# A change to a kernel

A Trainium2 kernel in raw Bass. Each change is traced through the code before it is run; then its result is given, and at the end why.

## The inputs

The reference program's inputs, by name, type and shape:

~~~text
L0_attn_q_x: float32 [8, 512, 256]
L0_attn_ln1_w: float32 [256]
L0_attn_ln1_b: float32 [256]
L0_attn_wq: float32 [256, 256]
L0_attn_bq: float32 [256]
L0_attn_wk: float32 [256, 256]
L0_attn_bk: float32 [256]
L0_attn_wv: float32 [256, 256]
L0_attn_bv: float32 [256]
L0_attn_wo: float32 [256, 256]
L0_attn_bo: float32 [256]
L0_attn_ln2_w: float32 [256]
L0_attn_ln2_b: float32 [256]
L0_attn_fc_w: float32 [256, 1024]
L0_attn_fc_b: float32 [1024]
L0_attn_proj_w: float32 [1024, 256]
L0_attn_proj_b: float32 [256]
L0_ffn_w_switch: float32 [256, 8]
L0_ffn_b_switch: float32 [8]
L0_ffn_w1: float32 [8, 256, 1024]
L0_ffn_b1: float32 [8, 1024]
L0_ffn_w2: float32 [8, 1024, 256]
L0_ffn_b2: float32 [8, 256]
~~~

## The kernel

This version passes the check below. Parts that the changes do not touch are left out, as marked.

~~~python
from collections import namedtuple
from contextlib import ExitStack
import concourse.bass as bass
from concourse import mybir
F32 = mybir.dt.float32
F32R = mybir.dt.float32r
BF16 = mybir.dt.bfloat16
I32 = mybir.dt.int32
ALU = mybir.AluOpType
ACT = mybir.ActivationFunctionType
AX = mybir.AxisListType.X
P = 128
# ... lines 13 to 16 left out
ExpertBufs = namedtuple("ExpertBufs", "table slot token scale rows unit stat mean_var rstd xts h fin hs")
ExpertSems = namedtuple("ExpertSems", "table token rows stat root unit turned xt xtl up relu down fin sent "
                                      "got1 got2 high1 low1 hlow")
Experts = namedtuple("Experts", "slots source target first end raw w1s w2s buf sem split w2p")
def build(nc, x_in, ln1_w, ln1_b, wq, bq, wk, bk, wv, bv, wo, bo, ln2_w, ln2_b,
          fc_w, fc_b, proj_w, proj_b, w_switch, b_switch, w1, b1, w2, b2, out):
    B, N, D = x_in.shape
    T = B * N
    NT = T // P
    NG = NT // GROUP
# ... lines 27 to 31 left out
    E = b_switch.shape[0]
    CAP = int(CAP_FACTOR * T / E)
    SLOTS = E * CAP
    ST = CAP // P
    EH = w1.shape[2]
    KE = EH // P
    PAIRS = KE // 2
# ... lines 39 to 43 left out
    assert KD == 2 and HEADS * HD == D and KE % 2 == 0 and ST == 2
# ... lines 45 to 47 left out
    mid_rows = nc.dram_tensor("mid_rows", [T, D], F32).ap()
    late_rows = nc.dram_tensor("late_rows", [T, D], F32).ap()
    qkv_rows = nc.dram_tensor("qkv_rows", [3, T, D], F32).ap()
    with ExitStack() as ctx:
        def sem(name):
            return ctx.enter_context(nc.semaphore(name))
        def sems(name, n):
            return [sem(f"{name}{i}") for i in range(n)]
        def tile(stack, name, shape, dt=F32):
            return stack.enter_context(nc.sbuf_tensor(name, shape, dt))
# ... lines 58 to 61 left out
        bank = [ctx.enter_context(nc.psum_tensor(f"bank{i}", [P, 512], F32)) for i in range(8)]
# ... lines 63 to 75 left out
        col_rows = E * KE + KM + 4 * KD
        cols = tile(ctx, "cols", [P, col_rows])
        C_FCB = E * KE
        C_LN = C_FCB + KM
        BO, PB = 0, D
        PROJ, BIASES = 3, 5 + E
        bias_rows = tile(ctx, "bias_rows", [P, (BIASES - PROJ) * D], F32R)
# ... lines 83 to 100 left out
        s_bias_split = sem("bias_split")
# ... lines 102 to 126 left out
        one = {f: sem(f"experts_{f}") for f in ("table", "token", "stat", "root", "unit", "turned", "xt", "xtl",
                                                "up", "relu", "down", "fin", "high1", "low1", "hlow")}
        ROWS_AHEAD = 4
        expert_sems = ExpertSems(
            rows=[sems(f"experts_rows{b}", ST) for b in range(ROWS_AHEAD)], sent=sems("experts_sent", 4),
            got1=sems("experts_got1", PAIRS), got2=sems("experts_got2", PAIRS), **one)
        def weight_buffers(stack, name):
            raw = tile(stack, f"{name}_raw", [P, KD, EH])
            w2s = tiles(stack, f"{name}_w2", 2, [P, KE, D])
            w1s = [tiles(stack, f"{name}_w1{b}", 2, [P, KD, EH], F32R) for b in range(2)]
            return raw, w1s, w2s
        def experts(stack, name, second, slots, source, target):
            raw, w1s, w2s = weight_buffers(stack, name)
# ... lines 140 to 146 left out
            buf = ExpertBufs(
                table=table, slot=slot, scale=scale,
                token=tile(stack, f"{n}_token", [P, E * ST], I32),
                rows=tiles(stack, f"{n}_rows", ROWS_AHEAD, [P, ST, D]),
# ... lines 151 to 156 left out
                fin=tiles(stack, f"{n}_fin", 4, [P, D]), hs=hs)
            return Experts(slots, source, target, second * E, (second + 1) * E, raw, w1s, w2s, buf, expert_sems, split, w2p)
# ... lines 159 to 161 left out
        def relus_made(u, whole):
            x, j = divmod(u, PAIRS)
            split = max(x - E, 0) * SPLIT + (min(j + whole, SPLIT) if x >= E else 0)
            return 2 * (u + 1) + split
        with ExitStack() as phase:
            x_all = tile(phase, "x_all", [P, NT, D])
            tile(phase, "below_values", [P, 2, SETS, 32])
            xa = experts(phase, "a", 0, None, x_rows, mid_rows)
# ... lines 170 to 177 left out
            xt_a = [rows[:, s].rearrange("p (k t) -> p k t", k=KD) for rows in xa.buf.rows
# ... lines 179 to 299 left out
        def issue_keys(engine, n, t):
            i, rows = n % 2, slice(n * P, (n + 1) * P)
            engine.dma_start(keys[i][t * HEADS:(t + 1) * HEADS, :, t * HD:(t + 1) * HD],
                             qkv_rows[1, rows, :].rearrange(
                                 "(s t) (h d) -> t h s d", t=8, h=HEADS)[t]).then_inc(s_kvin[i], 16)
        def issue_queries(engine, n, t):
            i, rows = n % 2, slice(n * P, (n + 1) * P)
            engine.dma_start(queries[i][t * HD:(t + 1) * HD, :, t * HEADS:(t + 1) * HEADS],
                             qkv_rows[0, rows, :].rearrange(
                                 "(s t) (d h) -> t d s h", t=8, d=HD)[t]).then_inc(s_qin[i], 16)
        def set_of(i, j):
            return 4 * j + i
        pieces = [
            (qkv_w, KD, [(wq, 0, D), (wk, D, D), (wv, 2 * D, D)]),
            (o_w, KD, [(wo, 0, D)]),
            (up_w, KD, [(fc_w, 0, HID)]),
            (down_w, KM, [(proj_w, 0, D)]),
        ]
        chunks = [(i, k, c) for i, (_, n, parts) in enumerate(pieces) for k in range(n)
                  for c in range(0, parts[-1][1] + parts[-1][2], D)]
        LATE = 6
        LN_OF = {2: 2}
        def ln_column(i, k):
            return cols[:, C_LN + i * KD + k:C_LN + i * KD + k + 1]
        FOLD = 4
        SHIFTED = 3 * KD
        last_row = small_a[:, 0:4].rearrange("p a t -> p (a t)")
        shift_of = [bank[6][:, 0:D], bank[6][:, D:2 * D], bank[7][:, 0:D]]
        def chunks_through(i):
            return sum(c[0] <= i for c in chunks)
        def piece_view(i):
            _, n, parts = pieces[i]
            return piece_raw[i % 2][:, 0:n * (parts[-1][1] + parts[-1][2])].rearrange("p (k n) -> p k n", k=n)
        def piece_loaded(i):
            return s_piece[i % 2], 16 * sum(len(pieces[j][2]) for j in range(i % 2, i + 1, 2))
        def piece_cut(i, w, k, c, given):
            cut = w[:, k, c:c + D]
# ... lines 337 to 342 stand in the diff
            def load_weights(x, ex, c):
                a, b = c * 2 * P, (c + 1) * 2 * P
                if x > ex.first:
                    sp.wait_ge(ex.sem.low1, parts_made(x - 1, c, False))
                sp.dma_start(ex.raw[:, :, a:b],
                             w1[x - ex.first, :, a:b].rearrange("(k p) n -> p k n", p=P)).then_inc(ex.sem.got1[c], 16)
                if x >= ex.first + 2:
                    sp.wait_ge(ex.sem.down, (x - 2) * PAIRS + c + 1)
                if x > ex.first and c < ex.split:
                    sp.wait_ge(ex.sem.high1, parts_made(x - 1, c, True))
                sp.dma_start(ex.w2s[x % 2][:, 2 * c:2 * c + 2],
                             w2[x - ex.first, a:b].rearrange("(k p) n -> p k n", p=P)).then_inc(ex.sem.got2[c], 16)
            def store_passed(n):
                sp.wait_ge(s_bmade, n + 2)
                sp.dma_start(out_rows[n * P:(n + 2) * P, :].rearrange("(t p) d -> p t d", p=P),
                             pass_b[:, n % GROUP:n % GROUP + 2]).then_inc(s_bstored[n // 2 % 2], 16)
            def store_in_place(n):
                g, first = n // GROUP, n % (2 * GROUP)
                sp.wait_ge(s_bplace, n - PASSED_IN_STEPS + 2)
                sp.dma_start(out_rows[n * P:(n + 2) * P, :].rearrange("(t p) d -> p t d", p=P),
                             x2[:, first:first + 2]).then_inc(s_bstored[n // 2 % 2], 16)
            def load_x(g):
                sp.dma_start(x_all[:, g * GROUP:(g + 1) * GROUP],
                             x_rows[g * GT:(g + 1) * GT, :].rearrange("(t p) d -> p t d", p=P)).then_inc(
                    s_x[GROUP + g - 1], 16)
            def store_quad(g):
                sp.wait_ge(s_amade, (g + 1) * GROUP)
                sp.dma_start(mid_rows[g * GT:(g + 1) * GT, :].rearrange("(t p) d -> p t d", p=P),
                             x_all[:, g * GROUP:(g + 1) * GROUP]).then_inc(s_astored, 16)
            for n in range(GROUP):
# ... lines 373 to 380 left out
            col_parts = [(b1.rearrange("e (m p) -> (e m) p", p=P), E * KE),
# ... lines 382 to 390 left out
            for c in range(PAIRS):
                load_weights(0, xa, c)
            for g in range(NG):
                if g == NG - 2:
                    sp.wait_ge(s_bias_split, 5)
                    sp.wait_ge(s_pool_const, 10)
                    for i, part in enumerate(bias_parts):
                        sp.dma_start(f32(bias_rows[i:i + 1, :]).rearrange("o (b d) -> o b d", b=BIASES - PROJ),
                                     f32(part[PROJ:BIASES, :])).then_inc(s_bias_rows, 16)
                    for c in range(PAIRS):
                        load_weights(1, xa, c)
                store_quad(g)
            def read_table(ex):
                sp.dma_start(ex.buf.table[:], ex.slots.rearrange("(c p) r -> p c r", p=P)).then_inc(ex.sem.table, 16)
# ... lines 405 to 412 left out
            for u in range(E * PAIRS):
                x, j = divmod(u, PAIRS)
                if x + 2 < E:
                    load_weights(x + 2, xa, j)
# ... lines 417 to 420 left out
                elif LATE <= u < LATE + len(chunks):
# ... lines 422 to 424 left out
                if u == LATE + SHIFTED:
                    sp.wait_ge(s_bias_split, 10)
# ... lines 427 to 434 left out
            def store_grids(n):
                i, rows = n % 2, slice(n * P, (n + 1) * P)
                sp.wait_ge(s_feat, n + 1)
                sp.wait_ge(s_val, n + 1)
                sp.dma_start(qkv_rows[:, rows, :].rearrange("c p d -> p c d"),
                             feats[i][:].rearrange("p (c d) -> p c d", c=3)).then_inc(s_grid[i], 16)
            def load_keys(n):
                i, rows = n % 2, slice(n * P, (n + 1) * P)
# ... lines 443 to 447 left out
                sp.dma_start(values[i][:, :, 0:HD], qkv_rows[2, rows, :].rearrange(
# ... lines 449 to 461 left out
            for i in range(4):
                sp.wait_ge(xa.sem.sent[i], 16 * (E * ST // 4))
            sp.wait_ge(xa.sem.down, E * PAIRS)
# ... lines 465 to 500 left out
        def _(pool):
# ... lines 502 to 541 left out
            def load_rows(x, ex):
                buf, token = ex.buf.rows[x % ROWS_AHEAD], ex.buf.token
                if x >= ex.first + ROWS_AHEAD:
                    pool.wait_ge(ex.sem.fin, (x - ROWS_AHEAD + 1) * ST)
                for s in range(ST):
                    c = (x - ex.first) * ST + s
                    if c == 0:
                        pool.wait_ge(ex.sem.token, ex.end // E)
                    pool.indirect_dma_start(
                        buf[:, s], None, ex.source,
                        bass.IndirectOffsetOnAxis(ap=token[:, c:c + 1], axis=0)).then_inc(ex.sem.rows[x % ROWS_AHEAD][s], 16)
            def root_rows(x, ex):
                mv, rs = ex.buf.mean_var[x % 2], ex.buf.rstd[x % 2]
# ... lines 555 to 560 left out
            def send_rows(x, ex):
# ... lines 562 to 566 left out
                for s in range(ST):
                    c = x * ST + s
                    pool.wait_ge(ex.sem.fin, c + 1)
                    pool.indirect_dma_start(
                        ex.target, bass.IndirectOffsetOnAxis(ap=ex.buf.slot[:, c - ex.first * ST], axis=0),
                        ex.buf.fin[c % 4][:], None, bounds_check=T - 1,
                        oob_is_err=False).then_inc(ex.sem.sent[c % 4], 16)
            def run_experts(ex, between=None):
# ... lines 575 to 577 left out
                for x in range(ex.first + 2, ex.first + ROWS_AHEAD):
                    load_rows(x, ex)
                for u in range(ex.first * PAIRS, ex.end * PAIRS + 2):
                    x, j = divmod(u, PAIRS)
                    if j == 0 and x + 1 < ex.end:
                        root_rows(x + 1, ex)
                    if u >= ex.first * PAIRS + 2:
                        px, pj = divmod(u - 2, PAIRS)
                        if pj == PAIRS - 1:
                            send_rows(px, ex)
                            if px + ROWS_AHEAD < ex.end:
                                load_rows(px + ROWS_AHEAD, ex)
                            if between:
                                between(px)
# ... lines 592 to 597 left out
            def pass_factors(b):
                these = slice(b * BATCH, (b + 1) * BATCH)
# ... lines 600 to 607 left out
            for g in range(NG):
                roots_a(g)
                if g == 2:
                    pool.memset(f32(bias_rows[:]), 0.0).then_inc(s_pool_const, 1)
# ... lines 612 to 620 left out
            run_experts(xa, clear_grids)
# ... lines 622 to 639 left out
            for i in range(4):
                pool.wait_ge(xa.sem.sent[i], 16 * (E * ST // 4))
            pool.wait_ge(xa.sem.down, E * PAIRS)
            pool.wait_ge(s_wlow, len(chunks))
            pool.wait_ge(s_folded, 2)
            for s in range(MID_STEPS):
                g_up, j_up = divmod(s - 10, GROUP)
                if 0 <= g_up < NG:
                    low_hidden(g_up, 2 * j_up)
# ... lines 649 to 666 left out
                if 0 <= g_up < NG:
                    low_hidden(g_up, 2 * j_up + 1)
# ... lines 669 to 681 left out
        def _(act):
# ... lines 683 to 701 left out
            def high_weights(x, ex, c):
                cut = (slice(None), slice(None), slice(c * 2 * P, (c + 1) * 2 * P))
# ... lines 704 to 707 left out
                if c < ex.split:
                    act.wait_ge(ex.sem.got2[c], 16 * (x + 1))
                    if x >= ex.first + 2:
                        act.wait_ge(ex.sem.down, (x - 2) * PAIRS + c + 1)
                    act.copy(ex.w2p[0][x % 2][:, 2 * c:2 * c + 2], ex.w2s[x % 2][:, 2 * c:2 * c + 2]).then_inc(ex.sem.high1, 1)
            def turn_rows(x, ex):
# ... lines 714 to 717 left out
                act.copy(ex.buf.xts[x % 2][0][:], src).then_inc(ex.sem.xt, 1)
            def relus(x, j, ex):
                u = x * PAIRS + j
                dst = bank[u % 2]
                for i in range(2):
                    m = (x - ex.first) * KE + 2 * j + i
# ... lines 724 to 726 left out
                    if i == 0 and u >= ex.first * PAIRS + 4:
                        act.wait_ge(ex.sem.down, u - 3)
                    act.activation(ex.buf.h[u % 4][:, i], dst[:, i * CAP:(i + 1) * CAP], ACT.Relu,
                                   bias=bias).then_inc(ex.sem.relu, 1)
                if j < ex.split:
                    act.wait_ge(ex.sem.relu, relus_made(u, False))
                    act.copy(ex.buf.hs[0][j][:], ex.buf.h[u % 4][:]).then_inc(ex.sem.relu, 1)
            def run_experts(ex, between=None):
                turn_rows(ex.first, ex)
                for u in range(ex.first * PAIRS, ex.end * PAIRS + 2):
                    x, j = divmod(u, PAIRS)
                    if x < ex.end:
                        relus(x, j, ex)
                        if j == 2 and x + 1 < ex.end:
                            turn_rows(x + 1, ex)
                    if x + 1 < ex.end:
                        high_weights(x + 1, ex, j)
                    if x < ex.end and between:
# ... lines 745 to 755 left out
            def soften_a(b):
                these = slice(b * BATCH, (b + 1) * BATCH)
# ... lines 758 to 775 left out
            for c in range(PAIRS):
                high_weights(0, xa, c)
# ... lines 778 to 795 left out
            run_experts(xa, middle_weights)
# ... lines 797 to 841 left out
            for i in range(4):
                act.wait_ge(xa.sem.sent[i], 16 * (E * ST // 4))
            act.wait_ge(s_wlow, len(chunks))
            act.wait_ge(s_folded, 2)
            for s in range(MID_STEPS):
# ... lines 847 to 850 left out
                g_up, j_up = divmod(s - 10, GROUP)
                if 0 <= g_up < NG:
                    gelus(g_up, 2 * j_up)
# ... lines 854 to 886 left out
                if 0 <= g_up < NG:
                    gelus(g_up, 2 * j_up + 1)
# ... lines 889 to 908 left out
        def _(dve):
# ... lines 910 to 979 left out
            def late(g):
                first = g * GROUP - LATE_FROM
                return slice(first, first + GROUP)
# ... lines 983 to 1033 left out
            def tokens_b():
# ... lines 1035 to 1039 left out
                dve.tensor_tensor(found_b[:, 0], found_b[:, 0], xb.buf.table[:, :, 0], ALU.add).then_inc(s_bpos, 1)
                dve.wait_ge(s_bpos, 6)
                dve.tensor_scalar(xb.buf.token[:], found_b[:, 0], 1.0, 0.0, ALU.subtract, ALU.max).then_inc(xb.sem.token, 1)
            def slots_b():
# ... lines 1044 to 1048 left out
                dve.scalar_tensor_tensor(out=xb.buf.slot[:, :, 0], in0=found_b[:, 0], scalar=-1.0, in1=found_b[:, 1],
                                         op0=ALU.add, op1=ALU.add).then_inc(s_bpos, 1)
                dve.tensor_tensor(xb.buf.scale[:, :, 0], found_b[:, 2], xb.buf.table[:, :, 1], ALU.add).then_inc(s_bpos, 1)
# ... lines 1052 to 1060 left out
            def low_weights(x, ex, c):
                high, low = ex.w1s[x % 2]
                cut = (slice(None), slice(None), slice(c * 2 * P, (c + 1) * 2 * P))
                dve.wait_ge(ex.sem.high1, parts_made(x, c, False))
                dve.tensor_tensor(low[cut], ex.raw[cut], f32(high[cut]), ALU.subtract).then_inc(ex.sem.low1, 1)
                if c < ex.split:
                    pair = slice(2 * c, 2 * c + 2)
                    dve.wait_ge(ex.sem.high1, parts_made(x, c, True))
                    dve.tensor_tensor(ex.w2p[1][x % 2][:, pair], ex.w2s[x % 2][:, pair], f32(ex.w2p[0][x % 2][:, pair]),
                                      ALU.subtract).then_inc(ex.sem.low1, 1)
            def low_hidden(u, ex):
                j = u % PAIRS
                dve.wait_ge(ex.sem.relu, relus_made(u, True))
                dve.tensor_tensor(ex.buf.hs[1][j][:], ex.buf.h[u % 4][:], f32(ex.buf.hs[0][j][:]),
                                  ALU.subtract).then_inc(ex.sem.hlow, 1)
            def norm_rows(x, ex, meanwhile=None):
                buf, unit = ex.buf.rows[x % ROWS_AHEAD], ex.buf.unit[x % 2]
                st, mv, rs = ex.buf.stat[x % 2], ex.buf.mean_var[x % 2], ex.buf.rstd[x % 2]
                for s in range(ST):
                    dve.wait_ge(ex.sem.rows[x % ROWS_AHEAD][s], 16 * (x // ROWS_AHEAD + 1))
                    dve.bn_stats(st[:, s], buf[:, s]).then_inc(ex.sem.stat, 1)
                    if s == 0 and meanwhile:
                        meanwhile(0, PAIRS // 2)
                for s in range(ST):
                    dve.wait_ge(ex.sem.stat, 2 * ST * x + s + 1)
                    dve.bn_aggr(mv[:, s], st[:, s]).then_inc(ex.sem.stat, 1)
                for s in range(ST):
                    if s == 0:
                        dve.wait_ge(ex.sem.root, 2 * (x + 1))
                    if s == 0 and x >= ex.first + 2:
                        dve.wait_ge(ex.sem.turned, x - 1)
                    dve.tensor_scalar(unit[:, s], buf[:, s], mv[:, s, 0:1], rs[:, s:s + 1], ALU.subtract,
                                      ALU.mult).then_inc(ex.sem.unit, 1)
                if meanwhile:
                    meanwhile(PAIRS // 2, PAIRS)
            def low_rows(x, ex):
                hi, lo = ex.buf.xts[x % 2]
                dve.wait_ge(ex.sem.xt, x + 1)
# ... lines 1099 to 1112 stand in the diff
                if ex.slots is None:
                    dve.wait_ge(s_atab, 3)
                    dve.tensor_scalar(ex.buf.token[:], ex.buf.slot[:, :, 0], T - 1, None, ALU.min).then_inc(ex.sem.token, 1)
                    dve.tensor_reduce(scale_a, found[:, :, 2:PARTS], AX, ALU.add).then_inc(s_atab, 1)
                    middle_biases()
                    dve.wait_ge(s_atab, 4)
                norm_rows(ex.first, ex, meanwhile)
                low_rows(ex.first, ex)
                for u in range(ex.first * PAIRS, ex.end * PAIRS + 2):
                    x, j = divmod(u, PAIRS)
                    if u > ex.first * PAIRS and (u - 1) // PAIRS < ex.end and (u - 1) % PAIRS < ex.split:
                        low_hidden(u - 1, ex)
                    if x < ex.end:
                        if j == 0 and x + 1 < ex.end:
                            norm_rows(x + 1, ex)
                        if j == 2 and x + 1 < ex.end:
                            low_rows(x + 1, ex)
                    if u >= ex.first * PAIRS + 2:
                        px, pj = divmod(u - 2, PAIRS)
                        if pj == PAIRS - 1:
                            finish(px, ex)
                    if x + 1 < ex.end:
                        low_weights(x + 1, ex, j)
                    if x < ex.end and between:
                        between(u)
            dve.memset(ones_bf[:], 1.0).then_inc(s_dve_const, 1)
            dve.memset(f32(ones_two[:]), 0.0).then_inc(s_dve_const, 1)
            dve.memset(centred[:], 0.0).then_inc(s_centred, 1)
            dve.memset(mean_mat[:], 1.0 / D).then_inc(s_centred, 1)
            dve.memset(seen_a[:, 0], 0.0).then_inc(s_aseen, 1)
            wide = [P, BATCH, E]
            def stats_a(g):
                for n in range(g * GROUP, (g + 1) * GROUP):
                    if g == 0:
                        dve.wait_ge(s_x[n], 16)
                    elif n % GROUP == 0:
# ... lines 1149 to 1153 left out
            def choose_a(b):
                these, step = slice(b * BATCH, (b + 1) * BATCH), 7 * b
# ... lines 1156 to 1184 left out
            def factors_a(b):
                these, step = slice(b * BATCH, (b + 1) * BATCH), 11 * b
# ... lines 1187 to 1212 left out
            def marks_a(b):
                these, step = slice(b * BATCH, (b + 1) * BATCH), 11 * b
# ... lines 1215 to 1226 left out
            def middle_biases():
# ... lines 1228 to 1231 left out
                dve.tensor_copy(high[:], bias_raw[:]).then_inc(s_bias_split, 1)
                dve.wait_ge(s_bias_split, 1)
                dve.tensor_tensor(low[:], bias_raw[:], f32(high[:]), ALU.subtract).then_inc(s_bias_split, 1)
                dve.wait_ge(s_bias_split, 2)
                dve.tensor_copy(high_q, by_dim).then_inc(s_bias_split, 1)
                dve.wait_ge(s_bias_split, 3)
                dve.tensor_tensor(low_q, by_dim, f32(high_q), ALU.subtract).then_inc(s_bias_split, 1)
                dve.tensor_copy(bias_q[:], bias_raw[0:3, :]).then_inc(s_bias_split, 1)
# ... lines 1240 to 1263 left out
            slot_a, scale_a = xa.buf.slot[:, :, 0], xa.buf.scale[:, :, 0]
# ... lines 1265 to 1271 left out
            def middle_weights(u):
# ... lines 1273 to 1296 left out
                if u == FOLD + 2:
# ... lines 1298 to 1301 left out
                    dve.tensor_tensor(bias_q[:], bank[5][0:3, 0:D], bias_q[:], ALU.add).then_inc(s_bias_split, 1)
                    dve.wait_ge(s_bias_split, 6)
                    dve.tensor_copy(high[:], bias_q[:]).then_inc(s_bias_split, 1)
                    dve.wait_ge(s_bias_split, 7)
                    dve.tensor_tensor(low[:], bias_q[:], f32(high[:]), ALU.subtract).then_inc(s_bias_split, 1)
                    dve.wait_ge(s_bias_split, 8)
                    dve.tensor_copy(high_q, by_dim).then_inc(s_bias_split, 1)
                    dve.wait_ge(s_bias_split, 9)
                    dve.tensor_tensor(low_q, by_dim, f32(high_q), ALU.subtract).then_inc(s_bias_split, 1)
            def while_rows_come(a, b):
                for c in range(a, b):
                    low_weights(0, xa, c)
            run_experts(xa, middle_weights, while_rows_come)
# ... lines 1315 to 1356 left out
            for i in range(4):
                dve.wait_ge(xa.sem.sent[i], 16 * (E * ST // 4))
            dve.wait_ge(xa.sem.down, E * PAIRS)
# ... lines 1360 to 1454 left out
        def _(pe):
            def mm(dst, left, right, start=False, stop=False):
                return pe.matmul(dst, left, right, start=start, stop=stop, skip_group_check=True)
            def product(dst, left, right, first, last):
                (lh, ll), (rh, rl) = left, right
                mm(dst, lh, rh, start=first)
                mm(dst, lh, rl)
                return mm(dst, ll, rh, stop=last)
            def add_bias(dst, rows, first):
                mm(dst, ones_two[:, 0:P], rows, start=first)
            def turn(dst, src, start=True, stop=True):
                return pe.matmul(dst, src, ident[:], is_transpose=True, start=start, stop=stop, skip_group_check=True)
            def idle_products(count):
                for _ in range(count):
                    mm(bank[5][:], ones_bf[:], upto[:].unsqueeze(1).broadcast_to([P, 4, P]), True, True)
# ... lines 1470 to 1474 left out
            def logits(g, dst):
                pe.wait_ge(s_bfeat, (g + 1) * GROUP)
                for k in range(KD):
                    for i in range(GROUP):
                        last = mm(dst[32 * i:32 * i + 32, 0:P], centred[:, k], feat[i][:, k], k == 0, k == KD - 1)
# ... lines 1480 to 1483 left out
            def count(g, dst):
# ... lines 1485 to 1487 left out
                mm(dst, upto[:], hot[:], start=True)
                for j in range(GROUP - 1):
                    mm(dst[:, j + 1:], ones_bf[:], hot[:, j:j + 1].broadcast_to([P, GROUP - 1 - j, E]))
                pe.wait_ge(s_bseen, 2 * g + 1)
                mm(dst, ones_bf[:], seen_sum[:, g % 2:g % 2 + 1].broadcast_to([P, GROUP, E]), stop=True).then_inc(s_bcount, 1)
            def slot_numbers(g):
                sums = bank[B_DOWN][:, 0:E * ST * 2].rearrange("p (e s f) -> p s e f", s=ST, f=2)
                for n in range(g * GROUP, (g + 1) * GROUP):
                    i = n - LATE_FROM
                    pe.wait_ge(s_bmark, i + 1 + i // GROUP + 1)
                    for s in range(ST):
                        last = mm(sums[:, s], mark_b[i][:, s * P:(s + 1) * P], left_number[:, i], i == 0 and s == 0,
                                  n == NT - 1)
                last.then_inc(s_bslot, 1)
            def slot_factors(g):
                sums = bank[B_DOWN + 1][:, 0:E * ST * 3].rearrange("p (e s f) -> p s e f", s=ST, f=3)
                pe.wait_ge(s_blate, 9 * (g - (NG - 2)) + 9)
                for n in range(g * GROUP, (g + 1) * GROUP):
                    i = n - LATE_FROM
                    for s in range(ST):
                        last = mm(sums[:, s], mark_b[i][:, s * P:(s + 1) * P], left_factor[:, i], i == 0 and s == 0,
                                  n == NT - 1)
                last.then_inc(s_bslot, 1)
            def turn_rows(x, ex):
                dst, unit = bank[4], ex.buf.unit[x % 2]
                pe.wait_ge(ex.sem.unit, ST * (x + 1))
                if x > ex.first:
                    pe.wait_ge(ex.sem.xtl, x)
                for k in range(KD):
                    for s in range(ST):
                        last = turn(dst[:, k * CAP + s * P:k * CAP + (s + 1) * P], unit[:, s, k * P:(k + 1) * P])
                last.then_inc(ex.sem.turned, 1)
            def up(x, j, ex):
                u = x * PAIRS + j
                dst = bank[u % 2]
                hi, lo = ex.w1s[x % 2]
                xh, xl = ex.buf.xts[x % 2]
                if j == 0:
                    pe.wait_ge(ex.sem.xtl, x + 1)
                pe.wait_ge(ex.sem.low1, parts_made(x, j, False))
                if u >= ex.first * PAIRS + 2:
                    pe.wait_ge(ex.sem.relu, relus_made(u - 2, False))
                for i in range(2):
                    m = 2 * j + i
                    for k in range(KD):
                        last = product(dst[:, i * CAP:(i + 1) * CAP],
                                       (hi[:, k, m * P:(m + 1) * P], lo[:, k, m * P:(m + 1) * P]),
                                       (xh[:, k], xl[:, k]), k == 0, k == KD - 1)
# ... lines 1536 to 1552 stand in the diff
                else:
                    pe.wait_ge(ex.sem.relu, relus_made(u, True))
                    pe.wait_ge(ex.sem.got2[j], 16 * (x + 1))
# ... lines 1556 to 1568 stand in the diff
                turn_rows(ex.first, ex)
                for u in range(ex.first * PAIRS, ex.end * PAIRS + 2):
                    x, j = divmod(u, PAIRS)
                    if x < ex.end:
                        up(x, j, ex)
                        if j == 2 and x + 1 < ex.end:
# ... lines 1575 to 1581 stand in the diff
                g = n // GROUP
                pe.wait_ge(*((s_x[n], 16) if g == 0 else (s_x[GROUP + g - 1], 16)))
                if n >= 3:
                    pe.wait_ge(s_axt, n - 2)
                for k in range(KD):
                    last = turn(bank[n % 3][:, k * P:(k + 1) * P], x_all[:, n, k * P:(k + 1) * P])
                last.then_inc(s_aturn, 1)
            def logits_a(g):
                pe.wait_ge(s_axt, (g + 1) * GROUP)
                if g == 0:
                    pe.wait_ge(s_centred, 3)
                else:
                    pe.wait_ge(s_alge, g)
                for k in range(KD):
                    for i in range(GROUP):
                        last = mm(bank[4][32 * i:32 * i + 32, 0:P], centred[:, k], xt_a[(g * GROUP + i) % 8][:, k],
                                  k == 0, k == KD - 1)
                last.then_inc(s_alog, 1)
            def turn_logits(g):
                pe.wait_ge(s_alge, g + 1)
                turn(bank[5 - 2 * (g * GROUP // BATCH)][:, g % 4 * P:(g % 4 + 1) * P], lgt_a[g % 2][:]).then_inc(s_alt, 1)
            def count_a(b):
                dst, b0 = bank[6][:, 0:BATCH * E].rearrange("p (t e) -> p t e", t=BATCH), b * BATCH
                pe.wait_ge(s_apick, 7 * (b + 1))
                pe.wait_ge(s_aseen, 2 * b + 1)
                if b >= 1:
                    pe.wait_ge(s_adisp, 11 * (b - 1) + 10)
                mm(dst, upto[:], hot_a[:, b0:b0 + BATCH], start=True)
                for j in range(BATCH - 1):
                    mm(dst[:, j + 1:], ones_bf[:], hot_a[:, b0 + j:b0 + j + 1].broadcast_to([P, BATCH - 1 - j, E]))
                mm(dst, ones_bf[:], seen_a[:, b:b + 1].broadcast_to([P, BATCH, E]), stop=True).then_inc(s_acount, 1)
            def slot_tokens(b):
                sums = bank[7][:, 0:E * ST * PARTS].rearrange("p (e s f) -> p s e f", s=ST, f=PARTS)
                pe.wait_ge(s_adisp, 11 * b + 9)
                for n in range(b * BATCH, (b + 1) * BATCH):
                    pe.wait_ge(s_amark, n + 1)
                    for s in range(ST):
                        last = mm(sums[:, s], mark_a[n % MARKS][:, s * P:(s + 1) * P], left_a[:, n], n == 0 and s == 0,
# ... lines 1620 to 1622 left out
            for g in range(NG + 2):
# ... lines 1624 to 1626 left out
                if g == 0:
# ... lines 1628 to 1630 left out
                    for k in range(KD):
                        last = mm(bank[7][:, 0:E], mean_mat[:], switch_w[:, k], k == 0, k == KD - 1)
# ... lines 1633 to 1645 left out
            def fold_ln1(u):
                if u == FOLD:
# ... lines 1648 to 1651 left out
                    mm(bank[6][:, 0:2 * D], last_row, piece_view(0)[:, KD - 1, 0:2 * D], True, True)
                    mm(bank[7][:, 0:D], last_row, piece_view(0)[:, KD - 1, 2 * D:3 * D], True, True)
                    for i in range(3):
                        for k in range(KD):
                            last = mm(bank[5][0:3, 0:D], fold_q[:, i, k], piece_view(0)[:, k, i * D:(i + 1) * D],
                                      i == k == 0, i == 2 and k == KD - 1)
                    last.then_inc(s_folded, 1)
            run_experts(xa, fold_ln1)
            pe.wait_ge(*piece_loaded(2))
            for m in range(KM):
                for k in range(KD):
                    last = mm(bank[B_DOWN][:, m:m + 1], piece_view(2)[:, k, m * P:(m + 1) * P], ln_column(3, k),
                              m == k == 0, m == KM - 1 and k == KD - 1)
            last.then_inc(s_folded, 1)
            def sum_kv(n):
# ... lines 1667 to 1669 left out
                for i in range(4):
                    for j in range(4):
                        last = mm(bank[B_ATT][32 * j:32 * j + 32, i * P:(i + 1) * P], values[n % 2][:, set_of(i, j)],
# ... lines 1673 to 1679 left out
            def sum_att(n):
                pe.wait_ge(s_kv, n + 1)
                pe.wait_ge(s_qin[n % 2], 16 * 8 * (n // 2 + 1))
                for i in range(4):
                    for j in range(4):
                        last = mm(bank[B_ATT][32 * j:32 * j + 32, i * P:(i + 1) * P], kv[:, i, 32 * j:32 * j + 32],
# ... lines 1686 to 1692 left out
            def up_mid(g, m):
                b, u = B_QK if g == STAGED and m % 2 else B_UP, g * KM + m
                if m == 0:
                    pe.wait_ge(s_hnl, (g + 1) * GROUP)
                if u == 0:
                    pe.wait_ge(s_fcb, 1)
                if b == B_QK and m == 1:
                    pe.wait_ge(s_feat, NT)
                elif b == B_QK or g == STAGED and m >= 2:
                    pe.wait_ge(s_hid, 2 * (u - 1))
                elif u >= 1:
                    pe.wait_ge(s_hid, 2 * u)
                for k in range(KD):
                    last = product(bank[b][:], (up_w[0][:, k, m * P:(m + 1) * P], up_w[1][:, k, m * P:(m + 1) * P]),
                                   (hnts[0][g % 2][:, k], hnts[1][g % 2][:, k]), k == 0, k == KD - 1)
                last.then_inc(s_up, 1)
            def down_mid(g, m):
                u = g * KM + m
                if m == 0 and g >= 1:
                    pe.wait_ge(s_x2, g * GROUP)
                for t in range(GROUP):
                    dst = bank[B_DOWN + t // 2][:, (t % 2) * D:(t % 2 + 1) * D]
                    if m == 0:
                        add_bias(dst, bias_rows[:, PB:PB + D], t % 2 == 0)
                    if t == 0:
                        pe.wait_ge(s_hidl, u + 1)
                    last = product(dst, (hids[0][u % 3][:, t * P:(t + 1) * P], hids[1][u % 3][:, t * P:(t + 1) * P]),
                                   (down_w[0][:, m], down_w[1][:, m]), False, m == KM - 1)
                last.then_inc(s_down, 1)
            def project(n):
                dst = bank[B_V][:, 0:D]
                pe.wait_ge(s_ol, n + 1)
                add_bias(dst, bias_rows[:, BO:BO + D], True)
                for k in range(KD):
                    last = product(dst, (ots[0][n % 2][:, k * P:(k + 1) * P], ots[1][n % 2][:, k * P:(k + 1) * P]),
                                   (o_w[0][:, k], o_w[1][:, k]), False, k == KD - 1)
                last.then_inc(s_wo, 1)
            def qkv(n, v_free):
                hi, lo = xnts[0][n % 2], xnts[1][n % 2]
                pe.wait_ge(s_xnl, n + 1)
                for b, c0, w, done in ((B_QK, 0, 2 * D, s_qk), (B_V, 2 * D, D, s_vv)):
                    dst = bank[b][:, 0:w]
                    if b == B_QK and n >= 1:
                        pe.wait_ge(s_feat, n)
                    if b == B_V and v_free:
                        pe.wait_ge(*v_free)
                    for k in range(KD):
# ... lines 1740 to 1745 stand in the diff
            idle_products(6)
            pe.wait_ge(s_bias_rows, 64)
            pe.wait_ge(s_wlow, len(chunks))
            IDLE_QKV, IDLE_KEYS = {2: 3, 3: 5, 4: 9}, {5: 6, 7: 4}
            turn_free = None
            v_free = None
            kv_free = None
# ... lines 1753 to 1758 stand in the diff
                    pe.wait_ge(s_zn, n + 2)
                    if turn_free:
                        pe.wait_ge(*turn_free)
                    for k in range(KD):
# ... lines 1763 to 1770 stand in the diff
                    logits(g, bank[B_V])
                    v_free = (s_blge, g + 1)
                idle_products(IDLE_QKV.get(s, 0))
                idle_products(IDLE_KEYS.get(s, 0))
                if s == 4:
                    qkv(s - 2, v_free)
                    v_free = (s_val, s - 1)
                if at(s, 4) is not None:
                    sum_kv(s - 4)
                if at(s, 5) is not None:
# ... lines 1781 to 1791 stand in the diff
                    turn_kv(s - 4)
                    kv_free = (s_kv, s - 3)
                for n in turned_at(s, 0):
                    pe.wait_ge(*turn_free)
                    turned(n, bank[B_TURN])
                    turn_free = (s_bfeat, n + 1)
                if at(s, 5) is not None:
# ... lines 1799 to 1804 stand in the diff
                    pe.wait_ge(s_hn, n + 1)
                    if turn_free:
                        pe.wait_ge(*turn_free)
                    for k in range(KD):
# ... lines 1809 to 1816 stand in the diff
                    turn_logits_b(g, bank[B_V])
                    v_free = (s_bpick, 7 * g + 1)
                if at(s, 4) is not None:
                    sum_att(s - 4)
                for n in turned_at(s, 1):
                    pe.wait_ge(*kv_free)
                    turned(n, bank[B_KV])
                    kv_free = (s_bfeat, n + 1)
                g = routed(s, 1)
                if g is not None and g < NG - 2:
                    pe.wait_ge(*kv_free)
                    count(g, bank[B_KV])
                    kv_free = (s_bdisp, 9 * g + 1)
                if 0 <= g_up < NG:
                    down_mid(g_up, 2 * j_up)
                if g == NG - 2:
                    pe.wait_ge(*kv_free)
                    count(g, bank[B_KV])
                    kv_free = (s_bpos, 1)
            g = NG - 1
            pe.wait_ge(*turn_free)
            pe.wait_ge(*v_free)
            pe.wait_ge(*kv_free)
            pe.wait_ge(s_att, 4 * NT)
            pe.wait_ge(s_hid, 2 * NG * KM)
            for n in range(g * GROUP, NT):
                turned(n, bank[(B_TURN, B_V, B_ATT, B_QK)[n % GROUP]])
            logits(g, bank[B_KV])
            turn_logits_b(g, bank[B_UP])
            slot_numbers(g - 1)
            count(g, bank[B_KV])
# ... lines 1848 to 1874 left out
~~~

## The check

Each version is built for the chip and then run in the instruction-level simulator with its race detector on. The run must end, and the outputs must be finite and agree with the reference within bounds. A version can fail by a data race, a semaphore race, a deadlock, NaN or inf, wrong values, a read of memory that it has not written, or a refusal by the build. The simulator fills memory that was never written with NaN and refuses most reads of bytes that still belong to an earlier tile.

## Change 1, to the kernel above

~~~diff
--- before.py
+++ after.py
@@ -337,6 +337,10 @@
             if i == 0 and c == 0:
                 return cut.rearrange("p (h d) -> p d h", h=HEADS) if given else cut.rearrange("p (d h) -> p d h", d=HD)
             return cut
+        def out_bank(x, s, ex):
+            if x == ex.end - 1 and s == 1:
+                return bank[5][:, 0:D]
+            return bank[2 + x % 2][:, s * D:(s + 1) * D]
         block = ctx.enter_context(nc.Block())
         @block.sync
         def _(sp):
@@ -1099,14 +1103,16 @@
                 dve.tensor_tensor(lo[:], bank[4][:].rearrange("p (k c) -> p k c", k=KD), f32(hi[:]),
                                   ALU.subtract).then_inc(ex.sem.xtl, 1)
             def finish(x, ex):
-                dst, buf = bank[2 + x % 2], ex.buf.rows[x % ROWS_AHEAD]
+                buf = ex.buf.rows[x % ROWS_AHEAD]
                 for s in range(ST):
                     c = x * ST + s
-                    if s == 0:
+                    if x == ex.end - 1:
+                        dve.wait_ge(ex.sem.down, (x + 1) * PAIRS - 1 + s)
+                    elif s == 0:
                         dve.wait_ge(ex.sem.down, (x + 1) * PAIRS)
                     if c >= ex.first * ST + 4:
                         dve.wait_ge(ex.sem.sent[c % 4], 16 * (c // 4))
-                    dve.scalar_tensor_tensor(out=ex.buf.fin[c % 4][:], in0=dst[:, s * D:(s + 1) * D],
+                    dve.scalar_tensor_tensor(out=ex.buf.fin[c % 4][:], in0=out_bank(x, s, ex),
                                              scalar=ex.buf.scale[:, c - ex.first * ST], in1=buf[:, s], op0=ALU.mult,
                                              op1=ALU.add).then_inc(ex.sem.fin, 1)
             def run_experts(ex, between=None, meanwhile=None):
@@ -1536,17 +1542,19 @@
                 last.then_inc(ex.sem.up, 1)
             def down(x, j, ex):
                 u = x * PAIRS + j
-                dst = bank[2 + x % 2]
                 h, w = ex.buf.h[u % 4], ex.w2s[x % 2]
                 if j == 0:
                     if x >= ex.first + 2:
                         pe.wait_ge(ex.sem.fin, ST * (x - 1))
+                    if x == E - 1:
+                        pe.wait_ge(s_bias_split, 6)
                     if x == 0:
                         pe.wait_ge(s_bias_rows, 32)
                         pe.wait_ge(s_pool_const, 10)
                         pe.wait_ge(s_dve_const, 6)
                     for s in range(ST):
-                        add_bias(dst[:, s * D:(s + 1) * D], bias_rows[:, (2 + x - ex.first) * D:(3 + x - ex.first) * D], s == 0)
+                        add_bias(out_bank(x, s, ex), bias_rows[:, (2 + x - ex.first) * D:(3 + x - ex.first) * D],
+                                 s == 0 or x == ex.end - 1)
                 if j < ex.split:
                     pe.wait_ge(ex.sem.low1, parts_made(x, j, True))
                     pe.wait_ge(ex.sem.hlow, (x - ex.first) * ex.split + j + 1)
@@ -1556,13 +1564,23 @@
                 for i in range(2):
                     m = 2 * j + i
                     for s in range(ST):
-                        out, rows = dst[:, s * D:(s + 1) * D], slice(s * P, (s + 1) * P)
+                        out, rows = out_bank(x, s, ex), slice(s * P, (s + 1) * P)
                         if j < ex.split:
                             last = product(out, (ex.buf.hs[0][j][:, i, rows], ex.buf.hs[1][j][:, i, rows]),
                                            (ex.w2p[0][x % 2][:, m], ex.w2p[1][x % 2][:, m]), False, m == KE - 1)
                         else:
                             last = mm(out, h[:, i, rows], w[:, m], stop=m == KE - 1)
                 last.then_inc(ex.sem.down, 1)
+            def down_last(x, ex):
+                pairs = (PAIRS - 2, PAIRS - 1)
+                for j in pairs:
+                    pe.wait_ge(ex.sem.relu, relus_made(x * PAIRS + j, True))
+                    pe.wait_ge(ex.sem.got2[j], 16 * (x + 1))
+                for s in range(ST):
+                    for m in range(2 * pairs[0], KE):
+                        last = mm(out_bank(x, s, ex), ex.buf.h[(x * PAIRS + m // 2) % 4][:, m % 2, s * P:(s + 1) * P],
+                                  ex.w2s[x % 2][:, m], stop=m == KE - 1)
+                    last.then_inc(ex.sem.down, 1)
             def run_experts(ex, between=None):
                 pe.wait_ge(ex.sem.token, ex.end // E)
                 idle_products(23 if ex.slots else 31)
@@ -1575,7 +1593,10 @@
                             turn_rows(x + 1, ex)
                     if u >= ex.first * PAIRS + 2:
                         px, pj = divmod(u - 2, PAIRS)
-                        down(px, pj, ex)
+                        if px < ex.end - 1 or pj < PAIRS - 2:
+                            down(px, pj, ex)
+                        elif pj == PAIRS - 1:
+                            down_last(px, ex)
                     if between:
                         between(u)
             def turn_x(n):
@@ -1740,6 +1761,7 @@
                         last = product(dst, (hi[:, k], lo[:, k]),
                                        (qkv_w[0][:, k, c0:c0 + w], qkv_w[1][:, k, c0:c0 + w]), k == 0, k == KD - 1)
                     last.then_inc(done, 1)
+            pe.wait_ge(xa.sem.fin, E * ST)
             idle_products(8)
             for i in range(4):
                 pe.wait_ge(xa.sem.sent[i], 16 * (E * ST // 4))
@@ -1753,6 +1775,8 @@
             for s in range(MID_STEPS):
                 g_up, j_up = divmod(s - 10, GROUP)
                 g_down, j_down = divmod(s - 11, GROUP)
+                if 0 <= g_up < NG:
+                    up_mid(g_up, 2 * j_up)
                 n = at(s, 2)
                 if n is not None:
                     dst = bank[B_TURN]
@@ -1763,8 +1787,6 @@
                         last = turn(dst[:, k * P:(k + 1) * P], zn[:, k * P:(k + 1) * P])
                     last.then_inc(s_znt, 1)
                     turn_free = (s_xnl, n + 1)
-                if 0 <= g_up < NG:
-                    up_mid(g_up, 2 * j_up)
                 g = routed(s, 0)
                 if g is not None:
                     pe.wait_ge(*v_free)
@@ -1781,11 +1803,11 @@
                     pe.wait_ge(*kv_free)
                     turn_o(s - 5)
                     kv_free = (s_ol, s - 4)
+                if 0 <= g_down < NG:
+                    down_mid(g_down, 2 * j_down + 1)
                 if at(s, 2) is not None and s != 4:
                     qkv(s - 2, v_free)
                     v_free = (s_val, s - 1)
-                if 0 <= g_down < NG:
-                    down_mid(g_down, 2 * j_down + 1)
                 if at(s, 4) is not None:
                     if kv_free:
                         pe.wait_ge(*kv_free)
@@ -1799,6 +1821,8 @@
                     pe.wait_ge(*v_free)
                     project(s - 5)
                     v_free = (s_xo, s - 4)
+                if 0 <= g_up < NG:
+                    up_mid(g_up, 2 * j_up + 1)
                 n = at(s, 6)
                 if n is not None:
                     dst = bank[B_TURN]
@@ -1809,8 +1833,6 @@
                         last = turn(dst[:, k * P:(k + 1) * P], hn[:, k * P:(k + 1) * P])
                     last.then_inc(s_hnt, 1)
                     turn_free = (s_hnl, n + 1)
-                if 0 <= g_up < NG:
-                    up_mid(g_up, 2 * j_up + 1)
                 g = routed(s, 0)
                 if g is not None:
                     pe.wait_ge(*v_free)
~~~

### Trace

1. Diff in order.
 - `out_bank`: the last expert's `s == 1` output moves to `bank[5][:, 0:D]`; all others stay in `bank[2 + x % 2]`.
 - `finish`: for the last expert, waits `down` at (x+1)·PAIRS − 1 + s.
 - `down`: new PE wait `s_bias_split` 6 at `x == E - 1`; bias start flag also set for `s == 1` of the last expert.
 - `down_last`: pairs PAIRS−2 and PAIRS−1 run together, s outermost, one `down` increment per s.
 - PE `run_experts`: skips pair PAIRS−2 of the last expert, then calls `down_last`.
 - New wait `xa.sem.fin` E·ST before `idle_products(8)`.
 - Mid loop: even `up_mid` before the zn turn, odd `down_mid` before `qkv`, odd `up_mid` before the hn turn.

2. `down` counts. An ordinary expert adds PAIRS. The last adds one each for j = 0..PAIRS−3, giving E·PAIRS−2 in xa, then two from `down_last`: E·PAIRS−1 after s = 0 and E·PAIRS after s = 1. `finish` for x = E−1 waits E·PAIRS−1+0 and then E·PAIRS; expert E−2 still waits (E−1)·PAIRS. ST == 2 is asserted, so the total agrees with `wait_ge(xa.sem.down, E * PAIRS)` on the other engines. xb starts from E·PAIRS and ends at 2·E·PAIRS in the same way. PE alone increments it, and matmuls complete in program order according to the Trainium skill's TensorE page.

3. Could holding back pair PAIRS−2 block a producer? `relus` waits `down` at u−3. For the last u = E·PAIRS−1 this is E·PAIRS−4, below the E·PAIRS−2 already delivered. `up` waits `relus_made(u - 2, False)`, which does not use `down`. `load_weights` and the ACT weight copy wait on `(x - 2) * PAIRS + c + 1`, at most (E−2)·PAIRS in xa. So both relu waits in `down_last` can be met.

4. Operands of `down_last`. m runs from 2(PAIRS−2) to KE−1, four values. h slot is `(x * PAIRS + m // 2) % 4`, half `m % 2`, matching `h[u % 4][:, i]` with m = 2j+i. The two pairs use neighbouring slots, and no later relu of the phase overwrites them. Waits on `relu` and `got2[j]` cover both tiles. This is the unsplit branch. SPLIT's value is left out; if it exceeded PAIRS−2, the plain fp32 `h` and `w2s` product would still be the required product, with both operands awaited.

5. Accumulation bits. The last expert's two halves now lie in different banks, so each needs its own start: `s == 0 or x == ex.end - 1` gives it. Bias on bank 3 (or 2) starts one group, bias on bank 5 the other. The Trainium skill's PSUM page says a first matmul clears the whole bank over the written quadrants; nothing else of value is in bank 5 then, provided earlier readers are done. Later products use start False and accumulate.

6. Who read bank 5 before, in xa? PE's `fold_ln1` at u = 4 writes `bank[5][0:3, 0:D]`; DVE reads it in `dve.tensor_tensor(bias_q[:], bank[5][0:3, 0:D], ...)`. Increments of `s_bias_split` before that: copy 1, subtract 2, `high_q` 3, `low_q` 4, `bias_q` 5. The bank-5 read is number 6, which is the value the new wait names. DVE reaches it at u = 6, while PE waits at iteration (E−1)·PAIRS+2; DVE needs no product of expert E−1 to get there. The wait orders that read before the overwrite.

7. In xb the `x == E - 1` wait never fires. What precedes bank 5? `idle_products(23)` already writes all of bank 5 at the head of PE `run_experts`, after `pe.wait_ge(ex.sem.token, ex.end // E)`, so any middle-phase reader must have ended by then in the passing code. After that only PE writes there until `down_last`. Any xb callback on other engines is left out; no printed line gives one that touches bank 5.

8. Who overwrites bank 5 after xa's last expert? Next PE writes are the `bank[B_DOWN][:, m:m + 1]` products, with no `fin` wait. B_DOWN's value is left out. Were it 5, `idle_products(8)`, which in the base follows with no wait for the reader of those columns, would destroy them; so it is not 5. Next is `idle_products(8)`, which does write bank 5, and `pe.wait_ge(xa.sem.fin, E * ST)` now stands before it. `finish` needs only `down` and `sent`, both already on their way, so there is no cycle.

9. PE writing bank 5 for s = 1 while DVE reads bank 2/3 for s = 0 uses different banks, so no collision. The operand is PSUM `[P, D]` with an SBUF `in1`, as before.

10. Even `up_mid` moved ahead of the zn turn. With q = s−10, at q = 0 it waits `s_hnl` 4 (taking GROUP 4 and delay 6 for `at(s, 6)`): hn 0..3 were turned by step 9. The zn turn following hn already waited `turn_free = (s_hnl, n + 1)`, the same value. At q = 4, hn through 7 and `s_hnl` 8. Its other wait is `s_fcb` 1 at u = 0 and, after that, `s_hid` for u−1, a GELU of step s−1, independent of the present step's turn as far as the printed loop shows.

11. Odd `down_mid` at step s is u = 2q−1, waiting `s_hidl` 2q, made by Pool's `low_hidden` in step s−1. Could its producer need the `qkv` now behind it? The GELU reuses `hids[u % 3]`, which calls for `down` of u−3 = 2q−4, issued at step s−2. Pool lines 649–666 are left out; as step s−1 work, no printed line ties them to step s's `qkv`. The `s_x2` wait applies to m == 0 only, hence not here.

12. Odd `up_mid` before the hn turn waits `s_hid` for 2q, ACT's first GELU of step s. ACT calls `gelus(g_up, 2 * j_up)` near the head of its step, after lines 847–850, which are left out; its buffer needs `down` 2q−3, issued at step s−1. Bank B_QK for the staged group waits `s_feat` NT at m = 1; all `qkv` calls precede it in either order. `turn_free`, `v_free` and `kv_free` are updated in unchanged relative order, since the moved calls touch none of them.

13. Weighing. No fault is established. The riskiest new access is the last expert's write and read of bank 5, closed by `pe.wait_ge(s_bias_split, 6)` in front and `pe.wait_ge(xa.sem.fin, E * ST)` behind. The remaining risk is a cycle through left-out lines of the mid loop. The forecast is that it passes.

Verdict before the run: it passes the check (chance of passing: 82 in 100).

### Result

The version passed the check. It also gave the right result on a Trainium2 chip.

## Why change 1 passed

A near version failed with a data race:

~~~text
PsumBankConflict: PSUM bank conflict (core 0): DVE READ(bank3) and the earlier PE WRITE(bank3) both use PSUM bank 3, partitions 0-31, and nothing orders them: the earlier instruction is PE instruction #836 and engine DVE is only synchronized with PE instructions through #832.
Prior Instruction I-8134 :  PE Matmult out=[dt.float32@bank3_set+256:[[512, 128], [1, 256]]] in=[dt.float32@a_w21_set+1792:[[2048, 128], [1, 256]], dt.float32@xa_h3_set+384:[[512, 128], [1, 128]]] start_tensor_calc=False stop_tensor_calc=True tile_size=(128, 128) tile_position=(0, 0)  update:S[experts_down]++1
[cut]
~~~

From that version to this one (the hunks that bear on the fault; 6 others are left out):

~~~diff
--- before.py
+++ after.py
@@ -338,4 +338,8 @@
                 return cut.rearrange("p (h d) -> p d h", h=HEADS) if given else cut.rearrange("p (d h) -> p d h", d=HD)
             return cut
+        def out_bank(x, s, ex):
+            if x == ex.end - 1 and s == 1:
+                return bank[5][:, 0:D]
+            return bank[2 + x % 2][:, s * D:(s + 1) * D]
         block = ctx.enter_context(nc.Block())
         @block.sync
@@ -1109,5 +1113,5 @@
                     if c >= ex.first * ST + 4:
                         dve.wait_ge(ex.sem.sent[c % 4], 16 * (c // 4))
-                    dve.scalar_tensor_tensor(out=ex.buf.fin[c % 4][:], in0=dst[:, s * D:(s + 1) * D],
+                    dve.scalar_tensor_tensor(out=ex.buf.fin[c % 4][:], in0=out_bank(x, s, ex),
                                              scalar=ex.buf.scale[:, c - ex.first * ST], in1=buf[:, s], op0=ALU.mult,
                                              op1=ALU.add).then_inc(ex.sem.fin, 1)
@@ -1573,5 +1579,5 @@
                 for s in range(ST):
                     for m in range(2 * pairs[0], KE):
-                        last = mm(dst[:, s * D:(s + 1) * D], ex.buf.h[(x * PAIRS + m // 2) % 4][:, m % 2, s * P:(s + 1) * P],
+                        last = mm(out_bank(x, s, ex), ex.buf.h[(x * PAIRS + m // 2) % 4][:, m % 2, s * P:(s + 1) * P],
                                   ex.w2s[x % 2][:, m], stop=m == KE - 1)
                     last.then_inc(ex.sem.down, 1)
~~~

The delicate place is the last expert's hand-over. `down_last` increments `down` after its `s == 0` matmuls, and `finish` may then read that half while PE is still writing `s == 1`.

Deciding rule, from the message and the Trainium skill's PSUM page: two engines must be ordered per bank and 32-partition quadrant. Disjoint columns of one bank still collide.

The near version wrote both halves through `dst[:, s * D:(s + 1) * D]` in one bank. Its message fits. The prior matmul writes `bank3_set+256`, the `s == 1` half, from `a_w21_set+1792`, which is 7·256, so m = 7. It carries the closing `experts_down` increment. PE #836 minus #832 is four matmuls, m = 4 to 7 of `s == 1`, so DVE had waited only for the end of `s == 0`. The DVE read is likely `finish`'s first `scalar_tensor_tensor`; the message does not quote it.

Here `return bank[5][:, 0:D]` moves `s == 1` elsewhere, and `in0=out_bank(x, s, ex)` reads from the same choice. DVE then reads bank 3 while PE writes bank 5.

The trace in hindsight. The forecast was right. Step 9 decided it: "uses different banks, so no collision". It is the exact danger that the near run shows, though step 13 ranked the reuse of bank 5 higher. No conclusion is false, but steps 10 and 12 give the `s_hid` wait of an ordinary group: for `g == STAGED` from m = 2 on, the printed `up_mid` waits only for `2 * (u - 1)`, a weaker wait. Recounted: `down` reaches E·PAIRS−2, then −1, then E·PAIRS; `s_bias_split` is 6 at the bank-5 read; `down_last` runs four values of m.

Step 4 left SPLIT open. Step 7 leaned on the passing code and unseen xb callbacks, step 8 inferred B_DOWN, and steps 10 to 12 rested partly on left-out mid-loop lines, with STAGED unseen. The pass settles in the simulator the doubt about a cycle there, and the chip gave the right result.

To carry over. When one PSUM result is split so that a reader may start on its first part while TensorE still writes the second, check that the two parts lie in different banks (or quadrants); disjoint columns of one bank are not enough.
